# Tile 1's partner rows built by shift matmuls on the TensorEngine instead of DMA loads, with the start-up schedule and semaphore counts adjusted

A Trainium2 kernel in raw Bass, reviewed for correctness before it was run.

## The reference

~~~python
import numpy as np
import jax
import jax.numpy as jnp
def _softmax(x, axis=-1):
    return jax.nn.softmax(x, axis=axis)
def _gelu(x):
    return jax.nn.gelu(x, approximate=True)
def _silu(x):
    return jax.nn.silu(x)
def _sigmoid(x):
    return jax.nn.sigmoid(x)
def _layernorm(x, axis=-1, eps=1e-05):
    m = jnp.mean(x, axis=axis, keepdims=True)
    v = jnp.var(x, axis=axis, keepdims=True)
    return (x - m) / jnp.sqrt(v + eps)
def _scatter_add(tgt, idx, src, axis=0):
    return tgt.at[idx].add(src)
def _segment_sum(src, seg, n):
    return jax.ops.segment_sum(src, seg, n)
kernel_name = 'mk_dlrm_tower_d1_rec_r8_eb191a'
def setup_inputs(seed: int=0):
    np.random.seed(seed)
    _w = jnp.asarray
    def _rec_inputs():
        import jax
        import jax.numpy as jnp
        _tk = jax.random.key(seed)
        dense_ctx = jax.random.normal(jax.random.fold_in(_tk, 190), (1024, 16), jnp.float32)
        ids = jnp.stack([jax.random.randint(jax.random.fold_in(_tk, 200 + f), (1024,), 0, v, jnp.int32) for f, v in enumerate([12500, 12500, 125000, 12500, 1000, 1250, 1250, 12500, 1250, 12500, 125000, 125000, 12500, 1000, 125000, 125000, 125000, 1000, 125000, 1250, 1250, 12500, 1000, 1000, 1000, 1000, 12500, 125000, 1250, 125000, 1000, 1250, 1000, 12500, 12500, 12500, 1250, 1250, 125000])], axis=1)
        tbl_0 = 0.05 * jax.random.normal(jax.random.fold_in(_tk, 500 + 0), (12500, 16), jnp.float32)
        tbl_1 = 0.05 * jax.random.normal(jax.random.fold_in(_tk, 500 + 1), (12500, 16), jnp.float32)
        tbl_2 = 0.05 * jax.random.normal(jax.random.fold_in(_tk, 500 + 2), (125000, 16), jnp.float32)
        tbl_3 = 0.05 * jax.random.normal(jax.random.fold_in(_tk, 500 + 3), (12500, 16), jnp.float32)
        tbl_4 = 0.05 * jax.random.normal(jax.random.fold_in(_tk, 500 + 4), (1000, 16), jnp.float32)
        tbl_5 = 0.05 * jax.random.normal(jax.random.fold_in(_tk, 500 + 5), (1250, 16), jnp.float32)
        tbl_6 = 0.05 * jax.random.normal(jax.random.fold_in(_tk, 500 + 6), (1250, 16), jnp.float32)
        tbl_7 = 0.05 * jax.random.normal(jax.random.fold_in(_tk, 500 + 7), (12500, 16), jnp.float32)
        tbl_8 = 0.05 * jax.random.normal(jax.random.fold_in(_tk, 500 + 8), (1250, 16), jnp.float32)
        tbl_9 = 0.05 * jax.random.normal(jax.random.fold_in(_tk, 500 + 9), (12500, 16), jnp.float32)
        tbl_10 = 0.05 * jax.random.normal(jax.random.fold_in(_tk, 500 + 10), (125000, 16), jnp.float32)
        tbl_11 = 0.05 * jax.random.normal(jax.random.fold_in(_tk, 500 + 11), (125000, 16), jnp.float32)
        tbl_12 = 0.05 * jax.random.normal(jax.random.fold_in(_tk, 500 + 12), (12500, 16), jnp.float32)
        tbl_13 = 0.05 * jax.random.normal(jax.random.fold_in(_tk, 500 + 13), (1000, 16), jnp.float32)
        tbl_14 = 0.05 * jax.random.normal(jax.random.fold_in(_tk, 500 + 14), (125000, 16), jnp.float32)
        tbl_15 = 0.05 * jax.random.normal(jax.random.fold_in(_tk, 500 + 15), (125000, 16), jnp.float32)
        tbl_16 = 0.05 * jax.random.normal(jax.random.fold_in(_tk, 500 + 16), (125000, 16), jnp.float32)
        tbl_17 = 0.05 * jax.random.normal(jax.random.fold_in(_tk, 500 + 17), (1000, 16), jnp.float32)
        tbl_18 = 0.05 * jax.random.normal(jax.random.fold_in(_tk, 500 + 18), (125000, 16), jnp.float32)
        tbl_19 = 0.05 * jax.random.normal(jax.random.fold_in(_tk, 500 + 19), (1250, 16), jnp.float32)
        tbl_20 = 0.05 * jax.random.normal(jax.random.fold_in(_tk, 500 + 20), (1250, 16), jnp.float32)
        tbl_21 = 0.05 * jax.random.normal(jax.random.fold_in(_tk, 500 + 21), (12500, 16), jnp.float32)
        tbl_22 = 0.05 * jax.random.normal(jax.random.fold_in(_tk, 500 + 22), (1000, 16), jnp.float32)
        tbl_23 = 0.05 * jax.random.normal(jax.random.fold_in(_tk, 500 + 23), (1000, 16), jnp.float32)
        tbl_24 = 0.05 * jax.random.normal(jax.random.fold_in(_tk, 500 + 24), (1000, 16), jnp.float32)
        tbl_25 = 0.05 * jax.random.normal(jax.random.fold_in(_tk, 500 + 25), (1000, 16), jnp.float32)
        tbl_26 = 0.05 * jax.random.normal(jax.random.fold_in(_tk, 500 + 26), (12500, 16), jnp.float32)
        tbl_27 = 0.05 * jax.random.normal(jax.random.fold_in(_tk, 500 + 27), (125000, 16), jnp.float32)
        tbl_28 = 0.05 * jax.random.normal(jax.random.fold_in(_tk, 500 + 28), (1250, 16), jnp.float32)
        tbl_29 = 0.05 * jax.random.normal(jax.random.fold_in(_tk, 500 + 29), (125000, 16), jnp.float32)
        tbl_30 = 0.05 * jax.random.normal(jax.random.fold_in(_tk, 500 + 30), (1000, 16), jnp.float32)
        tbl_31 = 0.05 * jax.random.normal(jax.random.fold_in(_tk, 500 + 31), (1250, 16), jnp.float32)
        tbl_32 = 0.05 * jax.random.normal(jax.random.fold_in(_tk, 500 + 32), (1000, 16), jnp.float32)
        tbl_33 = 0.05 * jax.random.normal(jax.random.fold_in(_tk, 500 + 33), (12500, 16), jnp.float32)
        tbl_34 = 0.05 * jax.random.normal(jax.random.fold_in(_tk, 500 + 34), (12500, 16), jnp.float32)
        tbl_35 = 0.05 * jax.random.normal(jax.random.fold_in(_tk, 500 + 35), (12500, 16), jnp.float32)
        tbl_36 = 0.05 * jax.random.normal(jax.random.fold_in(_tk, 500 + 36), (1250, 16), jnp.float32)
        tbl_37 = 0.05 * jax.random.normal(jax.random.fold_in(_tk, 500 + 37), (1250, 16), jnp.float32)
        tbl_38 = 0.05 * jax.random.normal(jax.random.fold_in(_tk, 500 + 38), (125000, 16), jnp.float32)
        _rk = jax.random.fold_in(_tk, 7)
        W_top1 = 0.05 * jax.random.normal(jax.random.fold_in(_tk, 801), (400, 512), jnp.float32)
        W_top2 = 0.0441942 * jax.random.normal(jax.random.fold_in(_tk, 802), (512, 256), jnp.float32)
        W_top3 = 0.0625 * jax.random.normal(jax.random.fold_in(_tk, 803), (256, 1), jnp.float32)
        b_top1 = jnp.zeros((512,), jnp.float32)
        b_top2 = jnp.zeros((256,), jnp.float32)
        return (dense_ctx, ids, tbl_0, tbl_1, tbl_2, tbl_3, tbl_4, tbl_5, tbl_6, tbl_7, tbl_8, tbl_9, tbl_10, tbl_11, tbl_12, tbl_13, tbl_14, tbl_15, tbl_16, tbl_17, tbl_18, tbl_19, tbl_20, tbl_21, tbl_22, tbl_23, tbl_24, tbl_25, tbl_26, tbl_27, tbl_28, tbl_29, tbl_30, tbl_31, tbl_32, tbl_33, tbl_34, tbl_35, tbl_36, tbl_37, tbl_38, W_top1, b_top1, W_top2, b_top2, W_top3)
    dense_ctx, ids, tbl_0, tbl_1, tbl_2, tbl_3, tbl_4, tbl_5, tbl_6, tbl_7, tbl_8, tbl_9, tbl_10, tbl_11, tbl_12, tbl_13, tbl_14, tbl_15, tbl_16, tbl_17, tbl_18, tbl_19, tbl_20, tbl_21, tbl_22, tbl_23, tbl_24, tbl_25, tbl_26, tbl_27, tbl_28, tbl_29, tbl_30, tbl_31, tbl_32, tbl_33, tbl_34, tbl_35, tbl_36, tbl_37, tbl_38, W_top1, b_top1, W_top2, b_top2, W_top3 = _rec_inputs()
    def _L0_rec_setup():
        import jax, jax.numpy as jnp
        import numpy as np
        B, F0, D = (256, 39, 16)
        CROSS = [128, 128, 128]
        key = jax.random.key(seed)
        k0, k1, k2, k3 = jax.random.split(key, 4)
        inputs = jax.random.normal(k0, (B, F0, D), dtype=jnp.float32)
        f0 = jax.random.normal(k1, (F0 * F0, CROSS[0]), dtype=jnp.float32) * 0.05
        f1 = jax.random.normal(k2, (CROSS[0] * F0, CROSS[1]), dtype=jnp.float32) * 0.05
        f2 = jax.random.normal(k3, (CROSS[1] * F0, CROSS[2]), dtype=jnp.float32) * 0.05
        return {'inputs': inputs, 'f0': f0, 'f1': f1, 'f2': f2}
    _L0_rec_all = _L0_rec_setup()
    _L0_rec_in = {k: v for k, v in _L0_rec_all.items() if k in ('f0', 'f1', 'f2')}
    del _L0_rec_all
    return {'dense_ctx': dense_ctx, 'ids': ids, 'tbl_0': tbl_0, 'tbl_1': tbl_1, 'tbl_2': tbl_2, 'tbl_3': tbl_3, 'tbl_4': tbl_4, 'tbl_5': tbl_5, 'tbl_6': tbl_6, 'tbl_7': tbl_7, 'tbl_8': tbl_8, 'tbl_9': tbl_9, 'tbl_10': tbl_10, 'tbl_11': tbl_11, 'tbl_12': tbl_12, 'tbl_13': tbl_13, 'tbl_14': tbl_14, 'tbl_15': tbl_15, 'tbl_16': tbl_16, 'tbl_17': tbl_17, 'tbl_18': tbl_18, 'tbl_19': tbl_19, 'tbl_20': tbl_20, 'tbl_21': tbl_21, 'tbl_22': tbl_22, 'tbl_23': tbl_23, 'tbl_24': tbl_24, 'tbl_25': tbl_25, 'tbl_26': tbl_26, 'tbl_27': tbl_27, 'tbl_28': tbl_28, 'tbl_29': tbl_29, 'tbl_30': tbl_30, 'tbl_31': tbl_31, 'tbl_32': tbl_32, 'tbl_33': tbl_33, 'tbl_34': tbl_34, 'tbl_35': tbl_35, 'tbl_36': tbl_36, 'tbl_37': tbl_37, 'tbl_38': tbl_38, 'W_top1': W_top1, 'b_top1': b_top1, 'W_top2': W_top2, 'b_top2': b_top2, 'W_top3': W_top3, 'L0_rec_f0': _L0_rec_in['f0'], 'L0_rec_f1': _L0_rec_in['f1'], 'L0_rec_f2': _L0_rec_in['f2']}
def reference(dense_ctx, ids, tbl_0, tbl_1, tbl_2, tbl_3, tbl_4, tbl_5, tbl_6, tbl_7, tbl_8, tbl_9, tbl_10, tbl_11, tbl_12, tbl_13, tbl_14, tbl_15, tbl_16, tbl_17, tbl_18, tbl_19, tbl_20, tbl_21, tbl_22, tbl_23, tbl_24, tbl_25, tbl_26, tbl_27, tbl_28, tbl_29, tbl_30, tbl_31, tbl_32, tbl_33, tbl_34, tbl_35, tbl_36, tbl_37, tbl_38, W_top1, b_top1, W_top2, b_top2, W_top3, L0_rec_f0, L0_rec_f1, L0_rec_f2):
    import jax
    import jax.numpy as jnp
    def _L0_rec_ref(inputs, f0, f1, f2):
        import jax, jax.numpy as jnp
        import numpy as np
        B, F0, D = (256, 39, 16)
        CROSS = [128, 128, 128]
        filters = [f0, f1, f2]
        x0 = inputs
        xk = inputs
        outs = []
        for W in filters:
            b, f, d = x0.shape
            g = xk.shape[1]
            z = jnp.einsum('bfd,bgd->bfgd', x0, xk).reshape(b, f * g, d)
            cur = jnp.einsum('bpd,pm->bmd', z, W)
            outs.append(cur)
            xk = cur
        result = jnp.concatenate(outs, axis=1)
        return jnp.sum(result, axis=-1)
    e = jnp.stack([tbl_0[ids[:, 0]], tbl_1[ids[:, 1]], tbl_2[ids[:, 2]], tbl_3[ids[:, 3]], tbl_4[ids[:, 4]], tbl_5[ids[:, 5]], tbl_6[ids[:, 6]], tbl_7[ids[:, 7]], tbl_8[ids[:, 8]], tbl_9[ids[:, 9]], tbl_10[ids[:, 10]], tbl_11[ids[:, 11]], tbl_12[ids[:, 12]], tbl_13[ids[:, 13]], tbl_14[ids[:, 14]], tbl_15[ids[:, 15]], tbl_16[ids[:, 16]], tbl_17[ids[:, 17]], tbl_18[ids[:, 18]], tbl_19[ids[:, 19]], tbl_20[ids[:, 20]], tbl_21[ids[:, 21]], tbl_22[ids[:, 22]], tbl_23[ids[:, 23]], tbl_24[ids[:, 24]], tbl_25[ids[:, 25]], tbl_26[ids[:, 26]], tbl_27[ids[:, 27]], tbl_28[ids[:, 28]], tbl_29[ids[:, 29]], tbl_30[ids[:, 30]], tbl_31[ids[:, 31]], tbl_32[ids[:, 32]], tbl_33[ids[:, 33]], tbl_34[ids[:, 34]], tbl_35[ids[:, 35]], tbl_36[ids[:, 36]], tbl_37[ids[:, 37]], tbl_38[ids[:, 38]]], axis=1)
    z = _L0_rec_ref(e, L0_rec_f0, L0_rec_f1, L0_rec_f2)
    z = z.reshape(z.shape[0], -1)
    h = jnp.concatenate([z, dense_ctx], axis=1)
    h = jnp.maximum(h @ W_top1 + b_top1, 0.0)
    h = jnp.maximum(h @ W_top2 + b_top2, 0.0)
    y = h @ W_top3
    return y
_drawn_inputs = setup_inputs
def setup_inputs(seed=0):
    import zlib
    import numpy as np
    out = dict(_drawn_inputs(seed))
    spreads = {'b_top1': (0.0, 0.566), 'b_top2': (0.0, 0.1)}
    factors = {'tbl_0': 4.454,
     'tbl_1': 4.719,
     'tbl_2': 4.728,
     'tbl_3': 5.007,
     'tbl_4': 4.876,
     'tbl_5': 4.884,
     'tbl_6': 4.847,
     'tbl_7': 4.815,
     'tbl_8': 4.935,
     'tbl_9': 4.569,
     'tbl_10': 5.1,
     'tbl_11': 4.552,
     'tbl_12': 4.261,
     'tbl_13': 4.464,
     'tbl_14': 4.4,
     'tbl_15': 4.824,
     'tbl_16': 5.047,
     'tbl_17': 4.797,
     'tbl_18': 5.097,
     'tbl_19': 4.865,
     'tbl_20': 4.922,
     'tbl_21': 4.914,
     'tbl_22': 4.447,
     'tbl_23': 4.604,
     'tbl_24': 4.557,
     'tbl_25': 4.516,
     'tbl_26': 4.786,
     'tbl_27': 5.022,
     'tbl_28': 4.66,
     'tbl_29': 4.95,
     'tbl_30': 4.858,
     'tbl_31': 4.302,
     'tbl_32': 4.796,
     'tbl_33': 4.766,
     'tbl_34': 4.292,
     'tbl_35': 4.626,
     'tbl_36': 4.879,
     'tbl_37': 4.841,
     'tbl_38': 4.907,
     'L0_rec_f1': 5.15,
     'L0_rec_f2': 8.0}
    for name, (base, spread) in spreads.items():
        noise = np.random.default_rng([zlib.crc32(name.encode()), seed]).standard_normal(out[name].shape)
        drawn = base * np.exp(spread * noise) if base else spread * noise
        out[name] = jnp.asarray(drawn.astype(out[name].dtype))
    for name, factor in factors.items():
        out[name] = (out[name] * factor).astype(out[name].dtype)
    return out
~~~

## The kernel before

This version passed the check below.

Parts that the change does not touch are left out, as marked.

~~~python
import concourse.bass as bass
from concourse import mybir
from contextlib import ExitStack
FP32 = mybir.dt.float32
F32R = mybir.dt.float32r
I32 = mybir.dt.int32
ALU = mybir.AluOpType
ACT = mybir.ActivationFunctionType
AX = mybir.AxisListType
B, F, D, H = 1024, 39, 16, 128
N1, N2, ND = 512, 256, 16
P = 128
BLK_B = P // D
TILE_B = 4 * BLK_B
QUADS = B // P
TILES, BLOCKS = 4, 16
COLS = 4 * P
REP = 3
FX = F + 1
SPARE = P - REP * F
PAIRK = 7
FULL = PAIRK - 1
WHOLE_SHIFTS = REP * FULL
END_FIELDS, END_SHIFTS = 10, 4
END = END_FIELDS * END_SHIFTS
LAST_ROWS = REP * END
X_AT = 320
X_LOADS, END_LOADS, WIDE_STORES, DIAG_LOADS = REP + 1, REP, 2, BLK_B
PARTNER_LOADS, LATE_LOADS = REP + 1, REP + 1 + REP
PIECES = 10
A_PIECES = [0, 2, 4, 6, 8]
D_PIECES = [1, 3, 5, 7, 9]
D_OPS = sum(min(4, F - 4 * q) for q in D_PIECES)
PARTS = 4 * len(A_PIECES)
WARM_UP = 14
TREE = 3
BANKS = 4
class Steps:
    def __init__(self, begin, lag):
        self.pair = [begin + 4 * k for k in range(PAIRK)]
        self.high = [x + 1 for x in self.pair]
        self.low = [x + 2 for x in self.pair]
        self.sum = [x + lag for x in self.pair]
        self.x_bank = begin - 2
        self.x_end = self.pair[FULL - 1] + 2
        self.cur1 = self.sum[-1] + 1
LATE = PAIRK // 2
S_USUAL, S_BEGIN = Steps(3, 7), Steps(8, 5)
S_X = 17
G_LAG = 4
G_STEP = {10 * n + 42: (0, n) for n in range(2, BLOCKS - G_LAG)}
G_STEP.update({49: (0, 0), 53: (0, 1), 2: (1, 12), 12: (1, 13), 22: (1, 14), 32: (1, 15)})
L3_STEP = 4
S_L3 = range(39, 39 + (F + L3_STEP - 1) // L3_STEP)
S_L3_COPY = 49
S_H1 = range(79, 79 + N1 // P)
S_RELU1 = range(83, 85)
S_H2 = range(119, 119 + N2 // P)
S_RELU2 = 122
S_Y = 159
Q_HALVE, Q_FINISH, Q_HIGH, Q_LOW = 7, 8, 9, 7
S_X_HIGH, S_X_LOW = 20, 28
LAST_HALVE, LAST_FINISH = [1, 7], [2, 8]
CURS = 3
FIELDS = 4
GATHERS = (F + FIELDS - 1) // FIELDS
WIDE = F + 20
def rows_of(k):
    return P if k < FULL else LAST_ROWS
def g_made(u, at):
    late = [s for s, (back, _) in G_STEP.items() if s < at and (back == 0 or u > 0)]
    return max(0, u * BLOCKS - G_LAG) + len(late)
def x_turned(u, at):
    return min(QUADS * TILES, u * TILES + 1 + len([i for i in range(TILES) if 4 * PIECES * i + S_X <= at]))
def cin_kernel(nc, t, out):
    ctx = ExitStack()
    with ctx:
        def sb(name, shape, dt=FP32):
            return ctx.enter_context(nc.sbuf_tensor(name, shape, dt))
        def bank(name):
            return ctx.enter_context(nc.psum_tensor(name, [P, 512], FP32))
        def sem(name):
            return ctx.enter_context(nc.semaphore(name))
# ... lines 84 to 116 left out
        G = sb("G", [P, TILES, FX, TILE_B])
# ... lines 118 to 130 left out
        h2_last = [pairs[:, 0:P], gx_bank[:, 0:P]]
        w0_raw = partners[1][:, 0:2, :].rearrange("p j c -> p (j c)")[:, 0:PAIRK * H].rearrange(
            "p (k m) -> p k m", m=H)
        w0_swapped = partners[1][:, 2:4, :].rearrange("p j c -> p (j c)")[:, 0:PAIRK * H].rearrange(
            "p (k m) -> p k m", m=H)
        w1_raw = [(parts[i][:, 0:n, :], slice(i * PARTS * H, (i * PARTS + n) * H))
                  for i, n in ((0, PARTS), (1, F - PARTS))]
        shift_rows = G[:].rearrange("p t f b -> p (t f b)")[:, 0:PAIRK * P].rearrange("p (k r) -> p k r", r=P)
        first_banks = pieces + [x_bank, pairs, gx_bank]
        first_pairs = partners[0]
        spare_rows = x_diag[1][:].rearrange("p n e b f -> p (n e b f)")
# ... lines 142 to 147 left out
        top_loaded = sem("top_loaded")
        ids_loaded = sem("ids_loaded")
        first_row_loaded = sem("first_row_loaded")
        w0_summed = sem("w0_summed")
        w0_hi_ready = sem("w0_hi_ready")
        w0_lo_ready = sem("w0_lo_ready")
        w1_hi_ready = sem("w1_hi_ready")
        w1_lo_ready = sem("w1_lo_ready")
        gathered = [sem(f"gathered{i}") for i in range(2)]
        rows_ready = sem("rows_ready")
        ones_set = sem("ones_set")
        x_rep_loaded = [sem(f"x_rep_loaded{i}") for i in range(2)]
        x_stack_loaded = sem("x_stack_loaded")
        x_end_loaded = [sem(f"x_end_loaded{i}") for i in range(2)]
        transposed = sem("transposed")
        x_cols_ready = sem("x_cols_ready")
        x_bank_ready = sem("x_bank_ready")
        first_partners = sem("first_partners")
        rows_stored = sem("rows_stored")
        wide_stored = sem("wide_stored")
        partners_loaded = [sem(f"partners_loaded{i}") for i in range(2)]
        partners_late = [sem(f"partners_late{i}") for i in range(2)]
        pairs_ready = sem("pairs_ready")
        pairs_hi_ready = sem("pairs_hi_ready")
        pairs_lo_ready = sem("pairs_lo_ready")
        pairs_used = sem("pairs_used")
        cur1_hi_ready = sem("cur1_hi_ready")
        cur1_lo_ready = sem("cur1_lo_ready")
        sum1_ready = sem("sum1_ready")
        l2d_ready = sem("l2d_ready")
        l2a_ready = sem("l2a_ready")
        acc_done = sem("acc_done")
        prod_done = sem("prod_done")
        tree_done = sem("tree_done")
        halved = sem("halved")
        cur2_ready = sem("cur2_ready")
        cur2_hi_ready = sem("cur2_hi_ready")
# ... lines 185 to 220 left out
        def _(sp):
# ... lines 222 to 227 left out
            for (part, cols), loaded in zip(w1_raw, w1_loaded):
                sp.dma_start(part, t["w1"][cols, :].rearrange("(f g) m -> g f m", g=H)).then_inc(loaded, 16)
            sp.dma_start(shift_rows, t["shift_rows"]).then_inc(const_loaded, 16)
            def store_tile(tile, i):
                gathers = value(sp, (tile - i % 2) * GATHERS * 8 + GATHERS * 16)
# ... lines 233 to 239 left out
                more = bass.AP(flat.tensor, flat.offset + (F + FIELDS) * COLS, [[D, P], [FIELDS * COLS, 4], [1, D]])
                sp.dma_start(more, src[:, 1:5, :]).then_inc(wide_stored, 16)
            def load_x(tile, i):
                wait(sp, pairs_ready, (tile - 1) * PAIRK)
                wait(sp, x_cols_ready, tile - 1)
                sp.wait_ge(rows_stored, (tile + 1) * 16)
                first = x_wide[bass.ds(tile, 1), 0:F, :].rearrange("o r c -> (o r) c")
                for r in range(REP):
                    sp.dma_start(x_rep[i % 2][r * F:(r + 1) * F, :], first).then_inc(x_rep_loaded[i % 2], 16)
                sp.dma_start(x_rep[i % 2][REP * F:P, :], first[0:SPARE, :]).then_inc(x_rep_loaded[i % 2], 16)
            def load_stack(tile):
                wait(sp, transposed, tile)
                first = x_wide[bass.ds(tile, 1), 0:F, :].rearrange("o r c -> (o r) c")
# ... lines 253 to 255 left out
                sp.dma_start(x_stack[0:F, P:2 * P], first[:, REP * P:4 * P]).then_inc(x_stack_loaded, 16)
            def load_end(tile, i):
                first = x_wide[bass.ds(tile, 1), 0:F, :].rearrange("o r c -> (o r) c")
                end = first[SPARE:SPARE + 1, :]
                src = bass.AP(end.tensor, end.offset, [[0, END_SHIFTS], [COLS, END_FIELDS], [1, COLS]])
                for r in range(REP):
                    sp.dma_start(x_end[i % 2][r * END:(r + 1) * END, :], src).then_inc(x_end_loaded[i % 2], 16)
            def load_partners(tile, i, a, b, loaded):
                if tile == 2 and a == 0:
                    sp.wait_ge(pairs_lo_ready, PAIRK)
                sp.wait_ge(wide_stored, (tile + 1) * WIDE_STORES * 16)
                flat = x_wide[bass.ds(tile, 1), :, :]
# ... lines 268 to 273 left out
                sp.dma_start(partners[i % 2][REP * F:P, a:b, :], src).then_inc(loaded[i % 2], 16)
            def load_late(tile, i):
                load_end(tile, i)
                load_partners(tile, i, LATE, FULL, partners_late)
                flat = x_wide[bass.ds(tile, 1), :, :]
                src = bass.AP(flat.tensor, flat.offset + (SPARE + WHOLE_SHIFTS) * COLS,
                              [[COLS, END_SHIFTS], [COLS, END_FIELDS], [1, COLS]])
                for r in range(REP):
                    sp.dma_start(partners[i % 2][r * END:(r + 1) * END, FULL, :], src
                                 ).then_inc(partners_late[i % 2], 16)
            def load_diag(tile, i, half):
                split, used = value(sp, tile + 1), value(sp, (tile - 1) * 4 + 2 * half + 2)
                sp.wait_ge(x_lo_ready, split)
                if isinstance(tile, int) and tile == 0:
                    sp.wait_ge(diag_cleared, half + 1)
                else:
                    sp.wait_ge(g_ready, used)
                for b in range(BLK_B):
                    at = slice(b * D, (b + 1) * D)
                    sp.dma_start(x_diag[half][at, :, :, b, :].bitcast(FP32), x_split[i % 2][at, 2 * half:2 * half + 2].bitcast(FP32)
                                 ).then_inc(x_diag_loaded[half], 16)
            store_tile(0, 0)
            load_x(0, 0)
            load_stack(0)
            load_end(0, 0)
            sp.wait_ge(wide_stored, WIDE_STORES * 16)
            store_tile(1, 1)
            load_x(1, 1)
            sp.wait_ge(w0_lo_ready, 1)
            sp.wait_ge(cur1_hi_ready, 1)
            load_partners(1, 1, 0, LATE, partners_loaded)
            load_late(1, 1)
            load_stack(1)
            def quad(u, first, last):
                for i in range(TILES):
                    tile, ahead = u * TILES + i, not (last and i >= TILES - 2)
                    if ahead:
                        store_tile(tile + 2, (i + 2) % TILES)
                    load_diag(tile, i, 0)
                    if ahead:
                        load_x(tile + 2, (i + 2) % TILES)
                        load_partners(tile + 2, (i + 2) % TILES, 0, LATE, partners_loaded)
                        load_late(tile + 2, (i + 2) % TILES)
                    if ahead:
                        load_stack(tile + 2)
                    load_diag(tile, i, 1)
                    if first and i == 0:
                        load_top()
            def load_top():
                sp.dma_start(w2[:], t["w2"].rearrange("(f g) m -> g f m", g=H)).then_inc(top_loaded, 16)
                sp.dma_start(wt1[:], t["wt1"].rearrange("(k p) n -> p k n", p=P)).then_inc(top_loaded, 16)
# ... lines 325 to 334 left out
        def _(pool):
            def find_rows(tile, i):
                wait(pool, gathered[i % 2], value(pool, (tile - i % 2) * GATHERS * 8))
                wait(pool, rows_stored, (tile - 1) * 16)
                wait(pool, wide_stored, (tile - 1) * WIDE_STORES * 16)
                pool.tensor_tensor(rows[i % 2][:], ids[:, bass.ds(tile, 1), :].rearrange("p o j -> p (o j)"),
                                   first_row[:], ALU.add).then_inc(rows_ready, 1)
                pool.wait_ge(rows_ready, value(pool, tile + 1))
            def gather(tile, i, j):
                pool.indirect_dma_start(
                    emb[i % 2][:, j, :], None, t["table"],
                    bass.IndirectOffsetOnAxis(ap=rows[i % 2][:, j:j + 1], axis=0)).then_inc(gathered[i % 2], 16)
            def add_parts(u, n):
                g, v, out4 = u * BLOCKS + n, parts[n % 2], tails[n % 2]
# ... lines 349 to 395 left out
        def _(act):
# ... lines 397 to 424 left out
            def copy_x_rep(tile, i):
                act.wait_ge(x_rep_loaded[i % 2], (tile - i % 2) * 8 * X_LOADS + 16 * X_LOADS)
                act.wait_ge(pairs_ready, tile * PAIRK)
                nc.scalar.activation(x_bank[:], x_rep[i % 2][:], ACT.Copy).then_inc(x_bank_ready, 1)
            def copy_x_end(tile, i):
                act.wait_ge(x_end_loaded[i % 2], (tile - i % 2) * 8 * END_LOADS + 16 * END_LOADS)
                act.wait_ge(pairs_ready, tile * PAIRK + FULL)
                nc.scalar.activation(x_bank[0:LAST_ROWS, :], x_end[i % 2][:], ACT.Copy).then_inc(x_bank_ready, 1)
            def take_first_high(k):
                rows = rows_of(k)
                act.wait_ge(pairs_ready, k + 1)
                wait(act, pairs_used, k - len(first_hi) + 1)
                nc.scalar.activation(first_hi[k % len(first_hi)][0:rows, :], first_pairs[0:rows, k, :], ACT.Copy
                                     ).then_inc(pairs_hi_ready, 1)
            def take_pairs_high(tile, i, k):
                g, buf, rows = tile * PAIRK + k, (i * PAIRK + k) % 2, rows_of(k)
                act.wait_ge(pairs_ready, g + 1)
                wait(act, pairs_used, g - 1)
                nc.scalar.activation(pairs_hi[buf][0:rows, :], pairs[0:rows, :], ACT.Copy).then_inc(pairs_hi_ready, 1)
            def copy_cur1_hi(tile, i):
                act.wait_ge(pairs_used, (tile + 1) * PAIRK)
                wait(act, l2d_ready, (tile - 1) * 4 * len(D_PIECES))
                nc.scalar.activation(cur1_hi[i % 2][:], cur1_bank[:], ACT.Copy).then_inc(cur1_hi_ready, 1)
            def copy_g(u, n):
                g = u * BLOCKS + n
# ... lines 450 to 478 left out
            act.wait_ge(w0_summed, 1)
            nc.scalar.activation(w0_hi[:, 0:FULL, :], w0_raw[:, 0:FULL, :], ACT.Copy)
            nc.scalar.activation(w0_lo[:, FULL, :], w0_raw[:, FULL, :], ACT.Copy).then_inc(w0_hi_ready, 1)
            for (part, cols), loaded in zip(w1_raw, w1_loaded):
                act.wait_ge(loaded, 16)
                nc.scalar.activation(w1_hi[:, cols], part.rearrange("p f m -> p (f m)"), ACT.Copy
                                     ).then_inc(w1_hi_ready, 1)
            act.wait_ge(ones_set, TILES)
            for k in range(PAIRK):
                take_first_high(k)
                if k == 0:
                    copy_x_cols(0, 0)
            copy_cur1_hi(0, 0)
            take_x_high(0, 0)
            act.wait_ge(w1_lo_ready, 2)
            def quad(u, first, last):
                for i in range(TILES):
                    tile, more = u * TILES + i, not (last and i == TILES - 1)
                    for s in range(4 * PIECES):
                        n, q = 4 * i + s // PIECES, s % PIECES
                        if q in A_PIECES:
                            weigh_piece(u, n, q)
                        at = 4 * PIECES * i + s
                        steps = S_BEGIN if first and i == 0 else S_USUAL
                        if more and s == steps.x_bank:
                            copy_x_rep(tile + 1, i + 1)
                        if more and s == steps.x_end:
                            copy_x_end(tile + 1, i + 1)
                        if more and s in steps.high:
                            take_pairs_high(tile + 1, i + 1, steps.high.index(s))
                        if more and s == S_X + 1:
                            copy_x_cols(tile + 1, (i + 1) % TILES)
                        if more and s == S_X_HIGH:
                            take_x_high(tile + 1, (i + 1) % TILES)
                        if q == Q_HIGH:
                            if n >= 2:
                                take_cur2_high(u, n - 2)
                            elif not first:
                                take_cur2_high(u - 1, BLOCKS + n - 2)
                        if at - 1 in G_STEP:
                            back, b = G_STEP[at - 1]
                            if u >= back:
                                copy_g(u - back, b)
                        if not first:
                            if at == S_L3_COPY:
                                copy_l3(u - 1)
                            if at in S_RELU1:
                                relu1(u - 1, S_RELU1.index(at))
                            if at == S_RELU2:
                                relu2(u - 1)
                            if at == S_Y:
                                copy_y(u - 1)
                        if more and s == steps.cur1:
                            copy_cur1_hi(tile + 1, i + 1)
            over_quads(act, quad)
# ... lines 534 to 551 left out
            copy_y(u)
        @block.vector
        def _(dve):
            def sum_piece(u, n, q):
                g, i = u * BLOCKS + n, D_PIECES.index(q)
                if i == 0:
                    dve.wait_ge(prod_done, g * len(A_PIECES) + 1)
                dve.wait_ge(l2d_ready, g * len(D_PIECES) + i + 1)
                src = pieces[(n * PIECES + q) % BANKS]
                for r in range(min(4, F - 4 * q)):
                    f, e = 4 * q + r, 4 * i + r
                    acc = parts[n % 2][:, r, :]
                    if i > 0 and r % 2 == 0:
                        dve.wait_ge(acc_done, g * D_OPS + min(e - 2, D_OPS))
                    nc.vector.scalar_tensor_tensor(acc, src[:, r * H:(r + 1) * H], x_cols[n // 4][:, n % 4, f:f + 1],
                                                   acc, ALU.mult, ALU.add).then_inc(acc_done, 1)
            def make_pairs(tile, i, k):
                g, rows = tile * PAIRK + k, rows_of(k)
                if k in (0, FULL):
                    dve.wait_ge(x_bank_ready, 2 * tile - (1 if k == 0 else 0))
                if k == 0:
                    dve.wait_ge(partners_loaded[i % 2], (tile + i % 2) * 8 * PARTNER_LOADS)
                if k == LATE:
                    dve.wait_ge(partners_late[i % 2], (tile + i % 2) * 8 * LATE_LOADS)
                dve.wait_ge(pairs_lo_ready, g)
                nc.vector.tensor_tensor(pairs[0:rows, :], partners[i % 2][0:rows, k, :], x_bank[0:rows, :],
                                        ALU.mult).then_inc(pairs_ready, 1)
            def make_first_pairs(k):
                rows = rows_of(k)
                dve.wait_ge(x_rep_loaded[0], 16 * X_LOADS)
                dve.wait_ge(first_partners, k + 1)
                if k == FULL:
                    dve.wait_ge(x_end_loaded[0], 16 * END_LOADS)
                x = x_rep[0] if k < FULL else x_end[0]
                nc.vector.tensor_tensor(first_pairs[0:rows, k, :], first_banks[k][0:rows, :], x[0:rows, :],
                                        ALU.mult).then_inc(pairs_ready, 1)
            def take_low_of(hi, lo, src, k):
                rows = rows_of(k)
                if k < FULL:
                    nc.vector.tensor_tensor(lo[0:rows, :], src, hi[0:rows, :].bitcast(FP32), ALU.subtract
                                            ).then_inc(pairs_lo_ready, 1)
                else:
                    nc.vector.scalar_tensor_tensor(lo[0:rows, :], hi[0:rows, :].bitcast(FP32),
                                                   take_low[0:rows, 0:1], src, ALU.mult, ALU.add
                                                   ).then_inc(pairs_lo_ready, 1)
            def take_first_low(k):
                dve.wait_ge(pairs_hi_ready, k + 1)
                wait(dve, pairs_used, k - len(first_lo) + 1)
                take_low_of(first_hi[k % len(first_hi)], first_lo[k % len(first_lo)], first_pairs[0:rows_of(k), k, :], k)
            def take_pairs_low(tile, i, k):
                g, buf = tile * PAIRK + k, (i * PAIRK + k) % 2
                dve.wait_ge(pairs_hi_ready, g + 1)
                wait(dve, pairs_used, g - 1)
                take_low_of(pairs_hi[buf], pairs_lo[buf], pairs[0:rows_of(k), :], k)
            def take_cur1(tile, col, i):
                dve.wait_ge(cur1_hi_ready, tile + 1)
                nc.vector.tensor_tensor(cur1_lo[i % 2][:], cur1_bank[:], cur1_hi[i % 2][:].bitcast(FP32),
                                        ALU.subtract).then_inc(cur1_lo_ready, 1)
                nc.vector.tensor_reduce(sum1[:, bass.ds(col, TILE_B)],
                                        cur1_bank[:].rearrange("p (b d) -> p b d", d=D), AX.X, ALU.add
                                        ).then_inc(sum1_ready, 1)
            def add_last_parts():
                g, v, out4 = QUADS * BLOCKS - 1, parts[(BLOCKS - 1) % 2], tails[(BLOCKS - 1) % 2]
                dve.wait_ge(prod_done, (g + 1) * len(A_PIECES))
                dve.wait_ge(acc_done, (g + 1) * D_OPS)
                nc.vector.tensor_tensor(v[:, 0:4], v[:, 0:4], v[:, 16:20], ALU.add).then_inc(last_added, 1)
                dve.wait_ge(cur2_ready, g - 1)
                dve.wait_ge(tree_done, g * TREE + 2)
                dve.wait_ge(last_added, 1)
                nc.vector.tensor_tensor(out4[:], v[:, 0:4], v[:, 4:8], ALU.add).then_inc(tree_done, 1)
            def halve_tails(u, n):
                g, v = u * BLOCKS + n, tails[n % 2]
                dve.wait_ge(tree_done, (g + 1) * TREE)
                nc.vector.tensor_tensor(v[:, 0:2], v[:, 0:2], v[:, 2:4], ALU.add).then_inc(halved, 1)
            def finish_cur2(u, n):
                g, v = u * BLOCKS + n, tails[n % 2]
                wait(dve, cur2_lo_ready, g - 1)
                dve.wait_ge(halved, g + 1)
                nc.vector.tensor_tensor(cur2[n % 2][:], v[:, 0], v[:, 1], ALU.add).then_inc(cur2_ready, 1)
            def take_cur2_low(u, n):
                g = u * BLOCKS + n
# ... lines 633 to 640 left out
            dve.wait_ge(w0_loaded, 2 * 16)
            nc.vector.tensor_tensor(w0_raw, w0_raw, w0_swapped, ALU.add).then_inc(w0_summed, 1)
            dve.wait_ge(const_loaded, 3 * 16)
            dve.wait_ge(w0_hi_ready, 1)
            nc.vector.tensor_tensor(w0_lo[:, 0:FULL, :], w0_raw[:, 0:FULL, :], w0_hi[:, 0:FULL, :].bitcast(FP32),
                                    ALU.subtract)
            nc.vector.scalar_tensor_tensor(w0_hi[:, FULL, :], w0_lo[:, FULL, :].bitcast(FP32), take_low[:, 1:2],
                                           w0_raw[:, FULL, :], ALU.mult, ALU.add).then_inc(w0_lo_ready, 1)
            for n, (part, cols) in enumerate(w1_raw):
                dve.wait_ge(w1_hi_ready, n + 1)
                nc.vector.tensor_tensor(w1_lo[:, cols], part.rearrange("p f m -> p (f m)"),
                                        w1_hi[:, cols].bitcast(FP32), ALU.subtract).then_inc(w1_lo_ready, 1)
            make_first_pairs(0)
            for k in range(1, PAIRK):
                make_first_pairs(k)
                take_first_low(k - 1)
            take_first_low(PAIRK - 1)
            take_cur1(0, 0, 0)
            take_x_low(0, 0)
            def quad(u, first, last):
                for i in range(TILES):
                    tile, more = u * TILES + i, not (last and i == TILES - 1)
                    for s in range(4 * PIECES):
                        n, q = 4 * i + s // PIECES, s % PIECES
                        if q in D_PIECES:
                            sum_piece(u, n, q)
                        if last and n == BLOCKS - 1:
                            if q in LAST_HALVE:
                                halve_tails(u, n - 2 + LAST_HALVE.index(q))
                            if q in LAST_FINISH:
                                finish_cur2(u, n - 2 + LAST_FINISH.index(q))
                        elif q in (Q_HALVE, Q_FINISH):
                            step = halve_tails if q == Q_HALVE else finish_cur2
                            if n >= 2:
                                step(u, n - 2)
                            elif not first:
                                step(u - 1, BLOCKS + n - 2)
                        steps = S_BEGIN if first and i == 0 else S_USUAL
                        if more and s in steps.pair:
                            make_pairs(tile + 1, i + 1, steps.pair.index(s))
                        if more and s in steps.low:
                            take_pairs_low(tile + 1, i + 1, steps.low.index(s))
                        if q == Q_LOW:
                            if n >= 3:
                                take_cur2_low(u, n - 3)
                            elif not first:
                                take_cur2_low(u - 1, BLOCKS + n - 3)
                        if more and s == S_X_LOW:
                            take_x_low(tile + 1, (i + 1) % TILES)
                        if more and s == steps.cur1 + 1:
                            take_cur1(tile + 1, (tile + 1) * TILE_B, i + 1)
            over_quads(dve, quad)
            take_cur2_low(QUADS - 1, BLOCKS - 3)
            add_last_parts()
            take_cur2_low(QUADS - 1, BLOCKS - 2)
            halve_tails(QUADS - 1, BLOCKS - 1)
            finish_cur2(QUADS - 1, BLOCKS - 1)
            take_cur2_low(QUADS - 1, BLOCKS - 1)
            dve.wait_ge(top_loaded, 7 * 16)
            dve.wait_ge(h2_ready, QUADS - 1)
            for m in (1, 3):
                dve.wait_ge(h1_last_ready, m + 1)
                nc.vector.tensor_scalar(h1[:, m, :], h1_last[m], bt1[:, m:m + 1], 0.0, ALU.add, ALU.max
                                        ).then_inc(h1_last_dve, 1)
            dve.wait_ge(h2_last_ready, 2)
            nc.vector.tensor_scalar(h2[:, 1, :], h2_last[1], bt2[:, 1:2], 0.0, ALU.add, ALU.max
                                    ).then_inc(h2_last_dve, 1)
        @block.tensor
        def _(pe):
            def transpose_x(tile, i, gs):
                pe.wait_ge(x_stack_loaded, (tile + 1) * (REP + 1) * 16)
                wait(pe, x_cols_ready, tile)
                wait(pe, g_copied, gs)
                nc.tensor.transpose(x_turns[0], x_stack[:, 0:P], ident[0:REP * F, 0:REP * F])
                nc.tensor.transpose(x_turns[1], x_stack[0:F, P:2 * P], ident[0:F, 0:F]).then_inc(transposed, 1)
            def shift_first(k):
                if k == 0:
                    pe.wait_ge(x_rep_loaded[0], 16 * X_LOADS)
                if first_banks[k] is gx_bank:
                    pe.wait_ge(x_cols_ready, 1)
                nc.tensor.matmul(first_banks[k][0:rows_of(k), :], shift_rows[:, k, 0:rows_of(k)],
                                 x_rep[0][:], start=True, stop=True).then_inc(first_partners, 1)
            def sum_pairs(tile, i, k):
                g, buf, rows = tile * PAIRK + k, (i * PAIRK + k) % 2, rows_of(k)
                pe.wait_ge(pairs_lo_ready, g + 1)
                if k == 0:
                    wait(pe, cur1_lo_ready, tile)
                    wait(pe, sum1_ready, tile)
                    if i == 1:
                        wait(pe, y_copied, tile // TILES - 1)
                    if i == 2:
                        wait(pe, l3_copied, tile // TILES)
                    if i == 3:
                        wait(pe, h1_copied, tile // TILES * 2)
                    if i == TILES:
                        wait(pe, h2_copied, tile // TILES - 1)
                hi, lo = pairs_hi[buf][0:rows, :], pairs_lo[buf][0:rows, :]
                if tile == 0:
                    hi, lo = first_hi[k % len(first_hi)][0:rows, :], first_lo[k % len(first_lo)][0:rows, :]
                if k < FULL:
                    nc.tensor.matmul(cur1_bank[:], w0_hi[0:rows, k, :], hi, start=k == 0, stop=False)
                    nc.tensor.matmul(cur1_bank[:], w0_lo[0:rows, k, :], hi, start=False, stop=False)
                nc.tensor.matmul(cur1_bank[:], w0_hi[0:rows, k, :], lo, start=False, stop=k == PAIRK - 1
                                 ).then_inc(pairs_used, 1)
            def layer2_piece(u, n, q):
                width = min(4, F - 4 * q) * H
                dst = pieces[(n * PIECES + q) % BANKS]
                g, back = (u * BLOCKS + n, q - BANKS) if q >= BANKS else (u * BLOCKS + n - 1, q - BANKS + PIECES)
                if back in D_PIECES:
                    wait(pe, acc_done, g * D_OPS + min(4 * (D_PIECES.index(back) + 1), D_OPS))
                else:
                    wait(pe, prod_done, g * len(A_PIECES) + A_PIECES.index(back) + 1)
                lo, hi = cur1_lo[n // 4 % 2], cur1_hi[n // 4 % 2]
                cols = slice(n % 4 * P, (n % 4 + 1) * P)
                ws = slice(4 * q * H, 4 * q * H + width)
                nc.tensor.matmul(dst[:, 0:width], hi[:, cols], w1_hi[:, ws], start=True, stop=False)
                nc.tensor.matmul(dst[:, 0:width], hi[:, cols], w1_lo[:, ws], start=False, stop=False)
                nc.tensor.matmul(dst[:, 0:width], lo[:, cols], w1_hi[:, ws], start=False, stop=True
                                 ).then_inc(l2d_ready if q in D_PIECES else l2a_ready, 1)
            def make_g(u, n, turned=QUADS * TILES):
                g = u * BLOCKS + n
# ... lines 762 to 770 left out
                nc.tensor.matmul(dst, hi, x_lo, start=False, stop=False)
                nc.tensor.matmul(dst, lo, x_hi, start=False, stop=True).then_inc(g_ready, 1)
            def layer3(u, step, tiles):
                if step == 0:
# ... lines 775 to 812 left out
            def warm_up(count, bank):
                for _ in range(count):
                    nc.tensor.matmul(bank[:], w1_hi[:, 0:P], w1_hi[:, 0:512], start=True, stop=True)
            pe.wait_ge(w1_hi_ready, 1)
            pe.wait_ge(gathered[0], GATHERS * 16)
            warm_up(WARM_UP, pieces[0])
            pe.wait_ge(const_loaded, 3 * 16)
            for k in range(PAIRK):
                shift_first(k)
                if k == 1:
# ... lines 823 to 826 left out
                if k >= 3:
                    sum_pairs(0, 0, k - 3)
            for k in range(PAIRK - 3, PAIRK):
                sum_pairs(0, 0, k)
            pe.wait_ge(w1_hi_ready, 2)
            pe.wait_ge(w1_lo_ready, 2)
            warm_up(6, pieces[3])
            def quad(u, first, last):
                for i in range(TILES):
                    tile, more = u * TILES + i, not (last and i == TILES - 1)
                    pe.wait_ge(cur1_hi_ready, tile + 1)
                    pe.wait_ge(cur1_lo_ready, tile + 1)
                    for s in range(4 * PIECES):
                        n, q = 4 * i + s // PIECES, s % PIECES
                        at = 4 * PIECES * i + s
                        layer2_piece(u, n, q)
                        if more and s == S_X:
                            transpose_x(tile + 1, (i + 1) % TILES, g_made(u, at))
                        steps = S_BEGIN if first and i == 0 else S_USUAL
                        if more and s in steps.sum:
                            sum_pairs(tile + 1, i + 1, steps.sum.index(s))
                        if at in G_STEP:
                            back, b = G_STEP[at]
                            if u >= back:
                                make_g(u - back, b, x_turned(u, at))
                        if not first:
                            if at in S_L3:
                                layer3(u - 1, S_L3.index(at), u * TILES + 2)
                            if at in S_H1:
                                if at == S_H1[0]:
                                    pe.wait_ge(l3_copied, u)
                                top1_early(u - 1, S_H1.index(at), h_sums, u * TILES + 3)
                                top1_late(u - 1, S_H1.index(at), h_sums)
                            if at in S_H2:
                                top2(u - 1, S_H2.index(at), h_sums, u * TILES + 4)
                            if at == S_Y:
                                top3(u - 1, min(u * TILES + 5, QUADS * TILES))
            over_quads(pe, quad)
# ... lines 865 to 869 left out
            make_g(u, BLOCKS - 2)
            warm_up(3, x_bank)
            pe.wait_ge(acc_done, QUADS * BLOCKS * D_OPS)
            pe.wait_ge(prod_done, QUADS * BLOCKS * len(A_PIECES))
# ... lines 874 to 900 left out
def kernel(**inputs):
# ... lines 902 to 953 left out
    t = {k: nc.dram_tensor(f"in_{k}", v.shape, mybir.dt.from_np(v.dtype), kind="ExternalInput").ap()
         for k, v in arrays.items()}
    t["x_wide"] = nc.dram_tensor("x_wide", (B // TILE_B, WIDE, COLS), FP32, kind="Internal").ap()
    out = nc.dram_tensor("out", (1, B), FP32, kind="ExternalOutput").ap()
# ... lines 958 to 961 left out
~~~

## The change

Tile 0 already gets its partner rows from one-hot shift matmuls; this version does the same for tile 1. `shift_second` writes each shifted group into `x_bank`, and `make_second_pairs` multiplies it by `x_rep[1]` or `x_end[1]`. The partner loads for tile 1 and their start-up wait disappear, so its pair work begins at step 6 instead of 8. ACT stops filling `x_bank` for tile 1, and the counts of `x_bank_ready`, `partners_loaded` and `partners_late` are lowered to match.

~~~diff
--- before.py
+++ after.py
@@ -44,9 +44,10 @@
         self.x_bank = begin - 2
         self.x_end = self.pair[FULL - 1] + 2
         self.cur1 = self.sum[-1] + 1
 LATE = PAIRK // 2
-S_USUAL, S_BEGIN = Steps(3, 7), Steps(8, 5)
+S_USUAL, S_BEGIN = Steps(3, 7), Steps(6, 5)
+S_SHIFT = [s - 2 for s in S_BEGIN.pair]
 S_X = 17
 G_LAG = 4
 G_STEP = {10 * n + 42: (0, n) for n in range(2, BLOCKS - G_LAG)}
 G_STEP.update({49: (0, 0), 53: (0, 1), 2: (1, 12), 12: (1, 13), 22: (1, 14), 32: (1, 15)})
@@ -162,8 +163,9 @@
         transposed = sem("transposed")
         x_cols_ready = sem("x_cols_ready")
         x_bank_ready = sem("x_bank_ready")
         first_partners = sem("first_partners")
+        second_partners = sem("second_partners")
         rows_stored = sem("rows_stored")
         wide_stored = sem("wide_stored")
         partners_loaded = [sem(f"partners_loaded{i}") for i in range(2)]
         partners_late = [sem(f"partners_late{i}") for i in range(2)]
@@ -298,13 +300,11 @@
             load_end(0, 0)
             sp.wait_ge(wide_stored, WIDE_STORES * 16)
             store_tile(1, 1)
             load_x(1, 1)
+            load_end(1, 1)
+            load_stack(1)
             sp.wait_ge(w0_lo_ready, 1)
-            sp.wait_ge(cur1_hi_ready, 1)
-            load_partners(1, 1, 0, LATE, partners_loaded)
-            load_late(1, 1)
-            load_stack(1)
             def quad(u, first, last):
                 for i in range(TILES):
                     tile, ahead = u * TILES + i, not (last and i >= TILES - 2)
                     if ahead:
@@ -499,11 +499,11 @@
                         if q in A_PIECES:
                             weigh_piece(u, n, q)
                         at = 4 * PIECES * i + s
                         steps = S_BEGIN if first and i == 0 else S_USUAL
-                        if more and s == steps.x_bank:
+                        if more and tile > 0 and s == steps.x_bank:
                             copy_x_rep(tile + 1, i + 1)
-                        if more and s == steps.x_end:
+                        if more and tile > 0 and s == steps.x_end:
                             copy_x_end(tile + 1, i + 1)
                         if more and s in steps.high:
                             take_pairs_high(tile + 1, i + 1, steps.high.index(s))
                         if more and s == S_X + 1:
@@ -567,15 +567,26 @@
                                                    acc, ALU.mult, ALU.add).then_inc(acc_done, 1)
             def make_pairs(tile, i, k):
                 g, rows = tile * PAIRK + k, rows_of(k)
                 if k in (0, FULL):
-                    dve.wait_ge(x_bank_ready, 2 * tile - (1 if k == 0 else 0))
+                    dve.wait_ge(x_bank_ready, 2 * (tile - 1) - (1 if k == 0 else 0))
                 if k == 0:
-                    dve.wait_ge(partners_loaded[i % 2], (tile + i % 2) * 8 * PARTNER_LOADS)
+                    dve.wait_ge(partners_loaded[i % 2], (tile - i % 2) * 8 * PARTNER_LOADS)
                 if k == LATE:
-                    dve.wait_ge(partners_late[i % 2], (tile + i % 2) * 8 * LATE_LOADS)
+                    dve.wait_ge(partners_late[i % 2], (tile - i % 2) * 8 * LATE_LOADS)
                 dve.wait_ge(pairs_lo_ready, g)
                 nc.vector.tensor_tensor(pairs[0:rows, :], partners[i % 2][0:rows, k, :], x_bank[0:rows, :],
+                                        ALU.mult).then_inc(pairs_ready, 1)
+            def make_second_pairs(k):
+                rows = rows_of(k)
+                if k == 0:
+                    dve.wait_ge(x_rep_loaded[1], 16 * X_LOADS)
+                if k == FULL:
+                    dve.wait_ge(x_end_loaded[1], 16 * END_LOADS)
+                dve.wait_ge(second_partners, k + 1)
+                dve.wait_ge(pairs_lo_ready, PAIRK + k)
+                x = x_rep[1] if k < FULL else x_end[1]
+                nc.vector.tensor_tensor(pairs[0:rows, :], x_bank[0:rows, :], x[0:rows, :],
                                         ALU.mult).then_inc(pairs_ready, 1)
             def make_first_pairs(k):
                 rows = rows_of(k)
                 dve.wait_ge(x_rep_loaded[0], 16 * X_LOADS)
@@ -676,9 +687,12 @@
                             elif not first:
                                 step(u - 1, BLOCKS + n - 2)
                         steps = S_BEGIN if first and i == 0 else S_USUAL
                         if more and s in steps.pair:
-                            make_pairs(tile + 1, i + 1, steps.pair.index(s))
+                            if tile == 0:
+                                make_second_pairs(steps.pair.index(s))
+                            else:
+                                make_pairs(tile + 1, i + 1, steps.pair.index(s))
                         if more and s in steps.low:
                             take_pairs_low(tile + 1, i + 1, steps.low.index(s))
                         if q == Q_LOW:
                             if n >= 3:
@@ -719,8 +733,14 @@
                 if first_banks[k] is gx_bank:
                     pe.wait_ge(x_cols_ready, 1)
                 nc.tensor.matmul(first_banks[k][0:rows_of(k), :], shift_rows[:, k, 0:rows_of(k)],
                                  x_rep[0][:], start=True, stop=True).then_inc(first_partners, 1)
+            def shift_second(k):
+                if k == 0:
+                    pe.wait_ge(x_rep_loaded[1], 16 * X_LOADS)
+                pe.wait_ge(pairs_ready, PAIRK + k)
+                nc.tensor.matmul(x_bank[0:rows_of(k), :], shift_rows[:, k, 0:rows_of(k)],
+                                 x_rep[1][:], start=True, stop=True).then_inc(second_partners, 1)
             def sum_pairs(tile, i, k):
                 g, buf, rows = tile * PAIRK + k, (i * PAIRK + k) % 2, rows_of(k)
                 pe.wait_ge(pairs_lo_ready, g + 1)
                 if k == 0:
@@ -842,8 +862,10 @@
                         layer2_piece(u, n, q)
                         if more and s == S_X:
                             transpose_x(tile + 1, (i + 1) % TILES, g_made(u, at))
                         steps = S_BEGIN if first and i == 0 else S_USUAL
+                        if tile == 0 and s in S_SHIFT:
+                            shift_second(S_SHIFT.index(s))
                         if more and s in steps.sum:
                             sum_pairs(tile + 1, i + 1, steps.sum.index(s))
                         if at in G_STEP:
                             back, b = G_STEP[at]
~~~

## The check

The check is the build for the chip, then a run in the instruction-level simulator with its race detector on. The run must end, and the outputs must be finite and agree with the reference within bounds. The ways it can end:

A. it passes
B. a data race: two accesses to the same memory (SBUF, PSUM or DRAM) that nothing orders, a PSUM bank conflict among them
C. a semaphore race: a wait that different increments can meet, or an increment or clear that is not ordered with a wait and can change what the wait sees
D. deadlock or hang: instructions wait on each other for ever, whether the build finds the cycle, the simulator stops, or the run times out
E. NaN or inf turns up in an output or on the way
F. wrong values: finite, but they differ from the reference by more than the check allows
G. a read of memory that was never written or still holds another tile's data, or an access out of bounds
H. the build refuses the kernel: no space, an operand or instruction that the hardware rules do not allow, or a check of the builder such as low-precision accumulation
I. the chip stops the program with an error

## The review, before the run

**`x_bank`.** `shift_second(0)` waits `pairs_ready` ≥ 7, so `make_first_pairs(4)` has read the bank. `shift_second(k)` waits 7+k, so the previous product has read the bank. DVE waits `second_partners` ≥ k+1. ACT's first `copy_x_rep` is now for tile 2 and waits `pairs_ready` ≥ 14. No two engines meet in this bank.

**`pairs`.** `pairs_lo_ready` ≥ 7+k covers the ACT read too, because the low step waits on the high step. Safe.

**`shift_rows` inside `G`.** The last shift is at step 28. The first `make_g` is at 49 on the same PE queue, and `copy_g` follows it. Safe.

**`x_rep[1]`, `x_end[1]`.** `load_x(3)` waits `pairs_ready` ≥ 14, which follows every PE and DVE read. `load_end(3)` comes later on SP. Safe.

**`load_end(1, 1)` moved up.** It reads rows 11 to 20 of `x_wide`, and `load_x(1, 1)` has already waited `rows_stored` ≥ 32. Safe.

**`load_stack(1)` moved up.** It waits `transposed` ≥ 1, which needs nothing later on SP.

**Counts.**
- `x_bank_ready` for tile 2 is 1, then 2.
- `partners_loaded` is 64 for tiles 2 and 3, and 128 for tile 5.
- `partners_late` is 112 for tiles 2 and 3.
- All match the loads that remain.

**Order of steps.** Shift is at 4+4k, pair at 6+4k, high at 7+4k, low at 8+4k and sum at 11+4k. Each wait points to an earlier step, and `cur1` at 36 follows the last sum at 35. There is no cycle.

**Shapes and operands.** The last group has 120 rows on both sides, and DVE has one PSUM input. The arithmetic is tile 0's.

**Python tests on `tile`.** `sum_pairs` already tests `tile == 0`, and `g_made` already tests `u > 0`. `tile > 0` asks nothing new.

**`wide_stored`: least trust.** Each `store_tile` issues two DMAs that add 32 in all. Pool waits on the running total before it reuses an `emb` buffer: `wait(pool, wide_stored, (tile - 1) * WIDE_STORES * 16)`. That total identifies particular stores only if the next tile's stores start after it has been reached.

SP supplied that order in three ways:
- Between tiles 0 and 1, by the explicit `sp.wait_ge(wide_stored, WIDE_STORES * 16)`.
- From tile 2 on, by `load_partners`, which waits `(tile + 1) * WIDE_STORES * 16` before the next `store_tile`.
- Between tiles 1 and 2, by the deleted `load_partners(1, 1, 0, LATE, ...)`, which waited for 64.

Nothing visible replaces the last one. After `store_tile(1, 1)`, SP waits on `rows_stored`, `transposed` and `w0_lo_ready`. It then enters `quad`, whose first act is `store_tile(2, 2)`.

That store waits for tile 2's gathers. Their `find_rows(2)` needs `wide_stored` ≥ 32 only, which is tile 0. Tile 1's and tile 2's wide stores can therefore be in flight together on one semaphore.

Pool's `find_rows(3)` waits for 64. Tile 0 gives 32; the other 32 may be, for example, 24 from tile 1 and 8 from tile 2. Gathers for tile 3 could then overwrite `emb[1]` while tile 1's store still reads it.

Sharing the SP queue does not repair this. The Trainium skill's "DMA: Bandwidth & Descriptors" says two in-flight DMAs sharing a semaphore can satisfy a wait before the earlier one lands, and that completion is not FIFO per issuing engine.

`load_partners(2)` waits for 96, but only after the tile 2 stores are issued. `rows_stored` keeps its order through `load_x(1, 1)`; `wide_stored` does not.

Two doubts remain: part of `store_tile` and the Pool schedule are not shown. A wait inside `store_tile` would make the explicit start-up wait redundant, which argues against one. In simulated time tile 1's stores probably finish early, so values may be right; the detector should still find a wait that different increments can meet.

Chances: A 0.27, B 0.08, C 0.55, D 0.03, E 0.01, F 0.02, G 0.01, H 0.02, I 0.01.

Forecast: C.

## The result

The version failed with a semaphore race.

~~~text
SemaphoreRace: SP (I-98) increments semaphore 127:wide_stored from 64 to 80 and is not ordered after Pool (I-1817)'s wait for it >= 64, which can be met by SP (I-80) (incremented it to 48), SP (I-81) (incremented it to 64) and also by SP (I-81) (incremented it to 64) and this update: on hardware the wait may pass after either.
~~~

## The repair

A later version passed the same check. Against the failing version:

~~~diff
--- before.py
+++ after.py
@@ -297,18 +297,19 @@
             store_tile(0, 0)
             load_x(0, 0)
             load_stack(0)
             load_end(0, 0)
             sp.wait_ge(wide_stored, WIDE_STORES * 16)
             store_tile(1, 1)
             load_x(1, 1)
             load_end(1, 1)
             load_stack(1)
+            sp.wait_ge(wide_stored, 2 * WIDE_STORES * 16)
             sp.wait_ge(w0_lo_ready, 1)
             def quad(u, first, last):
                 for i in range(TILES):
                     tile, ahead = u * TILES + i, not (last and i >= TILES - 2)
                     if ahead:
                         store_tile(tile + 2, (i + 2) % TILES)
                     load_diag(tile, i, 0)
                     if ahead:
                         load_x(tile + 2, (i + 2) % TILES)
~~~

## Why

**What the change removed.** `wide_stored` is one semaphore for every tile. The code counts two wide stores of 16 per tile (`WIDE_STORES` is 2). The totals are 32 after tile 0, 64 after tile 1 and 96 after tile 2.

Pool waits on the running total in `find_rows`: `wait(pool, wide_stored, (tile - 1) * WIDE_STORES * 16)`. For tile 3 that is 2 * 2 * 16 = 64. The wait means "tiles 0 and 1 are stored" only if no store of tile 2 can count before 64 is reached.

Before the change, SP kept that order at every step:
- Between tiles 0 and 1, `sp.wait_ge(wide_stored, WIDE_STORES * 16)` waits for 32.
- Between tiles 1 and 2, the start-up call `load_partners(1, 1, 0, LATE, partners_loaded)` waited for `(tile + 1) * WIDE_STORES * 16`, which is 64.
- Between tiles 2 and 3, `load_partners(tile + 2, ...)` inside `quad` waits for 96, and so on.

The change deleted the middle one with the loads it belonged to. The loads were no longer needed, but the wait inside the helper was.

**How the message arises.** After `store_tile(1, 1)`, the SP waits in the printed lines are on `rows_stored`, `transposed` and `w0_lo_ready`. Then `quad` starts with `store_tile(tile + 2, (i + 2) % TILES)`, which is tile 2.

Tile 2's gathers do not supply the order either, because `find_rows` for tile 2 asks for only 32. `load_partners` for tile 2 asks for 96, but only after tile 2's stores have been issued.

The tool's numbers fit this. I-80 and I-81 take the count to 48 and 64, so they are tile 1's two stores. I-98 goes from 64 to 80, so it is tile 2's first. Pool's wait for 64 can be met by 32 plus I-80 and I-81, or by 32 plus I-81 and I-98 with I-80 still in flight. The value 64 matches `find_rows` for tile 3.

**The repair.** The repair adds one line, `sp.wait_ge(wide_stored, 2 * WIDE_STORES * 16)`, before `quad`. When SP passes it, only four increments of 16 have ever been issued, so 64 requires all four. Tile 2's stores are issued after that, and Pool's wait has only one way to be met.

This is a cure: it restores the order that the deleted call supplied. It need not make SP wait for Pool, because Pool's condition is already true when tile 2's first wide store is issued.

**What has nothing to do with it.** Nothing else differs between the failing and the passing version. The following all stayed in the version that passed:
- `shift_second`, `make_second_pairs` and `S_SHIFT`
- `Steps(6, 5)`
- the lower counts in `make_pairs` and the `tile > 0` tests
- the earlier `load_end(1, 1)` and `load_stack(1)`
- the deletion of `sp.wait_ge(cur1_hi_ready, 1)`

**What is not settled.** Part of `store_tile` and the Pool schedule are left out. That the stores read `emb` is therefore inferred from the wait's place before the gathers. Whether the failing version's values were right is not run.

## On a chip

The early pass is real on a chip: the Trainium skill's "DMA: Bandwidth & Descriptors" says that when two DMAs in flight share a semaphore, the later one's increments can fill the count before the earlier one has landed. Tile 3's gathers could then overwrite bytes that tile 1's wide store is still reading, if that store reads `emb` (its source line is left out). The printed wide store fills rows 43 to 58 of `x_wide`, which no printed load reads for tile 1 any more, so by the code shown the damage might not reach the output; this is not run.

## The review in hindsight

The review named the fault and chose the right letter. The deciding step was to ask what else the deleted call had done: "Between tiles 1 and 2, by the deleted `load_partners(1, 1, 0, LATE, ...)`, which waited for 64." It then listed SP's remaining waits up to `store_tile(2, 2)` and checked that `find_rows` for tile 2 asks for only 32. That left the count of 64 open to a mixture of two tiles' stores.

There is one small flaw. The review put possibly correct values down to timing alone: "In simulated time tile 1's stores probably finish early, so values may be right". It did not follow the endangered bytes to a reader. The store named `more` starts at row `F + FIELDS`, which is 43, while the printed loads for tile 1 stay within rows 0 to 38 now that its `load_partners` and `load_late` calls are gone. For that store this is a second reason why values might be right, and it does not depend on timing; the line of the other wide store is left out.

## What to carry to other kernels

When a change deletes a load or a helper call, list the semaphore waits inside it and ask which later instructions on that queue they held back. Where one semaphore counts several DMAs, a wait for a running total names particular transfers only if no later transfer on it can count before that total is reached. Check each boundary between trips with numbers, the start-up ones first, because a loop that orders itself in steady state can depend on one start-up call for its first trip.
